# A change to a kernel

A Trainium2 kernel in Tile. Each change is traced through the code before it is run; then its result is given, and at the end why.

## The inputs

From the reference program:

~~~python
kernel_name = 'mk_flamingo_gated_d2_seqx_r2_5f9576'
~~~

The reference program's inputs, by name, type and shape:

~~~text
x: float32 [8, 100, 512]
ctx_1024: float32 [8, 722, 512]
mask_BxS2_ik0: int32 [8, 722]
g_xattn: float32 [2]
g_ffn: float32 [2]
L0_xattn_Wq: float32 [512, 512]
L0_xattn_bq: float32 [512]
L0_xattn_Wk: float32 [512, 512]
L0_xattn_bk: float32 [512]
L0_xattn_Wv: float32 [512, 512]
L0_xattn_bv: float32 [512]
L0_ffn_w1_w: float32 [2048, 512]
L0_ffn_w1_s: float32 [2048]
L0_ffn_w2_w: float32 [2048, 512]
L0_ffn_w2_s: float32 [2048]
L0_ffn_h1_w: float32 [2048, 2048]
L0_ffn_h1_s: float32 [2048]
L0_ffn_h2_w: float32 [2048, 2048]
L0_ffn_h2_s: float32 [2048]
L0_ffn_w3_w: float32 [512, 2048]
L0_ffn_w3_s: float32 [512]
L1_xattn_Wq: float32 [512, 512]
L1_xattn_bq: float32 [512]
L1_xattn_Wk: float32 [512, 512]
L1_xattn_bk: float32 [512]
L1_xattn_Wv: float32 [512, 512]
L1_xattn_bv: float32 [512]
L1_xattn_Wo: float32 [512, 512]
L1_xattn_bo: float32 [512]
L1_ffn_w_gate: float32 [2048, 512]
L1_ffn_w_up: float32 [2048, 512]
L1_ffn_w_down: float32 [512, 2048]
~~~

## The kernel

This version passes the check below. Parts that the changes do not touch are left out, as marked.

~~~python
import math
from contextlib import ExitStack
import concourse.bass as bass
import concourse.tile as tile
from concourse import mybir
from concourse._compat import with_exitstack
from concourse.masks import make_identity
F32 = mybir.dt.float32
F32R = mybir.dt.float32r
BF16 = mybir.dt.bfloat16
FP8 = mybir.dt.float8e4
I32 = mybir.dt.int32
U16 = mybir.dt.uint16
AF = mybir.ActivationFunctionType
ALU = mybir.AluOpType
AX = mybir.AxisListType
PSUM = bass.MemoryType.PSUM
ET = mybir.EngineType
ORDERED = {ET.PE, ET.DVE, ET.Activation, ET.Pool, ET.SP}
B, S, D = 8, 100, 512
SK = 722
H, W = 16, 32
T = B * S
P = 128
KC = D // P
HID = 2048
HC = HID // P
HALF = SK // 2
PARTS = [(0, 384), (384, SK - 384)]
KEYS = [(c * P, min(P, SK - c * P)) for c in range((SK + P - 1) // P)]
NK = len(KEYS)
TH, BH = T // 2, B // 2
EPS = 1e-5
MASK_C = 10000.0
MAGIC = 12582912.0
LOWEST = -3.0e38
MM = 1.0 / 600
def flow(tc: tile.TileContext, a: dict, out: bass.AP, verdict):
    nc = tc.nc
    short = verdict is not None
    top = ExitStack()
    top.enter_context(tc.manual_schedule(engines=ORDERED))
    def pool(es, name, bufs=1, side="left", **kw):
        name = name if short else name + "_all"
        return es.enter_context(
            tc.tile_pool(name=name, bufs=bufs, side=side, reuse_waits="tile", **kw)
        )
    const = pool(top, "const")
    small = pool(top, "small", 4)
    rows = pool(top, "rows", 2)
    kv_even = pool(top, "kv_even")
    wts = pool(top, "wts", 4)
    xts = pool(top, "xts")
    ps_sc = pool(top, "ps_sc", 4, space=PSUM)
    ps_p = pool(top, "ps_p", 2, space=PSUM)
    ps_t = pool(top, "ps_t", 2, space=PSUM)
    rooms = {}
    def load(name, shape, tag, home=const, src=None):
        t = home.tile(shape, F32, tag=tag, name=tag)
        nc.sync.dma_start(t, a[name] if src is None else src)
        return t
    def weights(src, shape, name):
        t = wts.tile(shape, F32, tag="w", name=name)
        nc.sync.dma_start(t, src)
        return t
    def four(tag, dtype=F32):
        return [xts.tile([P, TH], dtype, tag=f"{tag}{c}", name=f"{tag}{c}") for c in range(KC)]
    state = {"fill": iter(()), "owed": 0.0}
    def take(us):
        state["owed"] += us
        while state["owed"] > 0:
            spent = next(state["fill"], None)
            if spent is None:
                state["owed"] = 0.0
                return
            state["owed"] -= spent
    def refill(made):
        state["fill"] = made
        state["owed"] = 0.0
    mv = const.tile([S, B, 2], F32, tag="mv", name="mv")
    def ln_stats(b):
        st = small.tile([S, 6], F32, tag="st", name="st")
        nc.vector.bn_stats(st, x[:, b, :])
        nc.vector.bn_aggr(mv[:, b, :], st)
    def ln_rstd(b0, b1):
        n = b1 - b0
        v = small.tile([S, n], F32, tag="ln_v", name="ln_v")
        nc.vector.tensor_scalar_add(v, mv[:, b0:b1, 1], EPS)
        r = small.tile([S, n], F32, tag="ln_r", name="ln_r")
        nc.gpsimd.tensor_tensor(r, v, root[:, :n], ALU.pow)
        u = small.tile([S, n], F32, tag="ln_u", name="ln_u")
# ... lines 92 to 94 left out
        rstd = small.tile([S, n], F32, tag="ln_rstd", name="ln_rstd")
        nc.vector.tensor_mul(rstd, r, u)
        return rstd
    def ln_apply(dst, b, rstd):
        nc.vector.tensor_scalar(dst, x[:, b, :], mv[:, b, 0:1], rstd, ALU.subtract, ALU.mult)
    def ln_turned(h):
        rstd = ln_rstd(h * BH, (h + 1) * BH)
        def normal(i):
            xn = rows.tile([S, D], F32, tag="row", name="xn")
            ln_apply(xn, h * BH + i, rstd[:, i : i + 1])
            return xn
        xn = normal(0)
        yield None, None
        for i in range(BH):
            pt = ps_t.tile([P, KC, S], F32, tag="pst", name="ps_xn")
# ... lines 110 to 115 left out
    def load_ctx(i, part):
        k0, kn = PARTS[part]
        t = rooms["ctx"].tile([P, KC, PARTS[0][1]], F32, tag="ctxT", name=f"ctxT{i}_{part}")
        nc.sync.dma_start(t[:, :, :kn], a["ctxT"][i % B][:, :, k0 : k0 + kn])
        ctx_tiles[i, part] = t
    def projections(i, wk, wv, bk, more):
        home = rooms["kv_odd"] if i % 2 else kv_even
        kT = home.tile([P, KC, SK], F32, tag="kT", name=f"kT{i}")
        v = home.tile([P, NK, D], F32, tag="v", name=f"v{i}")
        if more:
            load_ctx(i + 1, 0)
        def make():
            for part, (k0, kn) in enumerate(PARTS):
                cT = ctx_tiles.pop((i, part))
                for oc in range(KC):
                    ps = ps_p.tile([P, 512], F32, tag="ps", name="ps_k")
                    for c in range(KC):
                        nc.tensor.matmul(
                            ps[:, :kn],
                            wk[:, c, oc * P : (oc + 1) * P],
                            cT[:, c, :kn],
                            start=(c == 0),
                            stop=(c == KC - 1),
                        )
                        if c == KC - 1:
                            nc.scalar.activation(
                                kT[:, oc, k0 : k0 + kn],
                                ps[:, :kn],
                                AF.Identity,
                                bias=bk[:, oc : oc + 1],
                            )
                        yield kn * MM
                for kc, (r0, rn) in enumerate(KEYS):
                    if not k0 <= r0 < k0 + kn:
                        continue
                    ps = ps_p.tile([P, 512], F32, tag="ps", name="ps_v")
                    for c in range(KC):
                        nc.tensor.matmul(
                            ps[:rn, :],
                            cT[:, c, r0 - k0 : r0 - k0 + rn],
                            wv[:, c, :],
                            start=(c == 0),
                            stop=(c == KC - 1),
                        )
                        if c == KC - 1:
                            nc.vector.tensor_copy(v[:rn, kc, :], ps[:rn, :])
                        yield D * MM
                if more and part == 0:
                    load_ctx(i + 1, 1)
        return kT, v, make()
    def queries(h, wq, bq, xT, dst):
        for cols, pt in ln_turned(h):
            if pt is not None:
                for c in range(KC):
                    nc.vector.tensor_copy(xT[c][:, cols], pt[:, c, :])
            yield
        for oc in range(KC):
            ps = ps_t.tile([P, 512], F32, tag="pst", name="ps_q")
            for c in range(KC):
                nc.tensor.matmul(
                    ps[:, :TH],
                    wq[:, c, oc * P : (oc + 1) * P],
                    xT[c],
                    start=(c == 0),
                    stop=(c == KC - 1),
                )
            nc.vector.tensor_scalar(
                dst[oc], ps[:, :TH], bq[:, oc : oc + 1], 1.0 / math.sqrt(W), ALU.add, ALU.mult
            )
            yield
    def turned_room():
        return [
            rooms["pT"].tile([P, TH], F32, tag="pT", name="xT", bufs=6) for _ in range(KC)
        ]
    def attention(layer, kv, follow, qT, bias_of, between, wo, bv, bo, pick):
        gate = tg[:S, layer : layer + 1]
        def scores(b, oc, h, kT, bias, ps, m2):
# ... lines 193 to 195 left out
            for j in range(4):
                rs = slice(j * W, (j + 1) * W)
                t = ps_sc.tile([P, 512], F32, tag="sc", name="sc")
# ... lines 199 to 217 left out
        def exponents(oc, ps, m2, sums):
            negm = small.tile([S, 4], F32, tag="negm", name="negm")
# ... lines 220 to 230 left out
        def turn(ps, c, vector):
            k0, kn = KEYS[c]
            bank = ps_t.tile([P, 512], F32, tag="pst", name="ps_pT")
            pt = bank[:, : 4 * S].rearrange("p (j s) -> p j s", j=4)
            for j in range(4):
                nc.tensor.transpose(pt[:kn, j, :], ps[j][:, k0 : k0 + kn], ident[:S, :S])
            sb = rooms["pT"].tile([P, 4, S], F32, tag="pT", name="pT", bufs=6)
            if vector and c % 2 == 0:
                nc.vector.tensor_copy(sb[:kn], pt[:kn])
            else:
                nc.scalar.copy(sb[:kn], pt[:kn])
            return sb, bank[:, 4 * S : 5 * S]
        def values(oc, v, pT, o, oT):
            for c, (k0, kn) in enumerate(KEYS):
                for j in range(4):
                    cols = slice((4 * oc + j) * W, (4 * oc + j + 1) * W)
                    nc.tensor.matmul(
                        o[j * W : (j + 1) * W, :],
                        v[:kn, c, cols],
                        pT[c][:kn, j, :],
                        start=(c == 0),
                        stop=(c == NK - 1),
                    )
            nc.vector.tensor_copy(oT[:, oc, :], o)
        def finish(b, oT, sums):
            rinv = small.tile([S, H], F32, tag="rinv", name="rinv")
            nc.vector.reciprocal(rinv, sums)
            yield
            if wo is None:
                pt = ps_t.tile([P, 512], F32, tag="pst", name="ps_ob")
# ... lines 261 to 263 left out
                t = rows.tile([S, D], F32, tag="row", name="t")
# ... lines 265 to 271 left out
            else:
                pr = ps_t.tile([P, 512], F32, tag="pst", name="ps_rT")
                nc.tensor.transpose(pr[:H, :S], rinv, ident[:S, :S])
                yield
                rT = small.tile([H, S], F32, tag="rT", name="rT")
                nc.vector.tensor_copy(rT, pr[:H, :S])
                yield
                pt = ps_t.tile([P, KC, S], F32, tag="pst", name="ps_r")
# ... lines 280 to 284 left out
                ps = ps_t.tile([P, 512], F32, tag="pst", name="ps_wo")
                for c in range(KC):
                    nc.tensor.matmul(
                        ps[:S, :], oT[:, c, :], wo[:, c, :], start=(c == 0), stop=(c == KC - 1)
                    )
                yield
                t = rows.tile([S, D], F32, tag="row", name="t")
                nc.vector.tensor_add(t, ps[:S, :], bo)
            yield
            nc.vector.scalar_tensor_tensor(x[:, b, :], t, gate, x[:, b, :], ALU.mult, ALU.add)
            ln_stats(b)
        held = None
        exps = ending = iter(())
        def settle():
            b0, oc0, v0, ps0, oT0, sums0 = held
            vector = layer == 0 or b0 < B - 1
            got = []
            for c in range(NK):
                got.append(turn(ps0, c, vector))
                take(0.74)
                if c in (0, 2, 4):
                    next(exps, None)
            values(oc0, v0, [g[0] for g in got], got[NK - 2][1], oT0)
            if oc0 < KC - 1:
                return iter(())
            end = finish(b0, oT0, sums0)
            next(end)
            return end
        nxt = kv
        for b in range(B):
            for _ in state["fill"]:
                pass
            kT, v = nxt[:2]
            nxt = follow(b)
            refill(nxt[2])
            bias = bias_of(b)
            sums = small.tile([S, H], F32, tag="sums", name="sums")
            oT = rooms["oT"].tile([P, KC, S], F32, tag="oT", name="oT")
            for oc in range(KC):
                ps = [rooms["p"].tile([S, SK], F32, tag="p", name="p") for _ in range(4)]
                m2 = small.tile([S, 4, 2], F32, tag="m2", name="m2")
                scores(b, oc, 0, kT, bias, ps, m2)
                for i in range(5):
                    next(exps, None)
                    take(0.66)
                    if i:
                        next(ending, None)
                for _ in exps:
                    pass
                scores(b, oc, 1, kT, bias, ps, m2)
                exps = exponents(oc, ps, m2, sums)
                for _ in range(3):
                    take(0.73)
                    next(ending, None)
                for _ in ending:
                    pass
                next(exps)
                between(b, oc)
                if held is not None:
                    ending = settle()
                held = (b, oc, v, ps, oT, sums)
        def last():
            for _ in exps:
                yield
            take(1.5)
            for _ in settle():
                yield
        return last()
    WT = F32R if short else F32
    COST = TH / 2400 * (1 if short else 4) + 0.016
    def block(src, shape, name):
        w = wts.tile(shape, WT, tag="w", name=name)
        nc.gpsimd.dma_start(w, src)
        return w
    def split(two, cols, src):
        if short:
            nc.scalar.copy(two[0][:, cols], src)
            nc.vector.tensor_sub(two[1][:, cols], src, two[0][:, cols].bitcast(F32))
        else:
            nc.scalar.copy(two[0][:, cols], src)
    HI_LO = (("xa", "xc"), ("xb", "xa")) if short else (("xa",), ("xb",))
    def normalised(h, tags):
        xs = list(zip(*[four(t, WT) for t in tags]))
        for cols, pt in ln_turned(h):
            if pt is not None:
                for c in range(KC):
                    split(xs[c], cols, pt[:, c, :])
            yield xs
    def product(acc, w, ins):
        for c, two in enumerate(ins):
            for k, part in enumerate(two):
                nc.tensor.matmul(
                    acc[:, :TH],
                    w[:, c, :],
                    part,
                    start=(c == 0 and k == 0),
                    stop=(c == len(ins) - 1 and k == len(two) - 1),
                )
                if (c, k) < (len(ins) - 1, len(two) - 1):
                    yield COST
    def feed_forward(hf, xs, sets, early_work, side_work, before_down, after_down):
        everything = slice(0, TH)
        def parts(home, oc):
            tags = ("hi", "lo") if short else ("hi",)
            return [
                home(oc).tile([P, TH], WT, tag=f"{t}{oc}", name=f"{t}{oc}") for t in tags
            ]
        h = []
        for op in range(HC // 2):
            w = block(a["w12"][op], [P, 2, 2, KC, P], "w12")
            for j in range(2):
                oc = 2 * op + j
                acc = []
                for m in range(2):
                    acc.append(ps_sc.tile([P, 512], F32, tag="sc", name="ps_h"))
                    yield from product(acc[m], w[:, m, j, :, :], xs)
                    if m == 0:
                        g = rows.tile([P, TH], F32, tag="g", name="g")
# ... lines 403 to 406 left out
                nc.vector.scalar_tensor_tensor(
                    g, acc[1][:, :TH], scales["w2_s"][:, oc : oc + 1], g, ALU.mult, ALU.mult
                )
                two = parts(sets[0], oc)
                split(two, everything, g)
                h.append(two)
                yield COST
        for layer, m in enumerate(("h1", "h2")):
            outs = []
            for oc in range(HC):
                w = block(a[m + "_w"][oc], [P, HC, P], m)
                acc = ps_sc.tile([P, 512], F32, tag="sc", name="ps_h")
                yield from product(acc, w, h)
                g = rows.tile([P, TH], F32, tag="g", name="g")
                nc.scalar.activation(
                    g, acc[:, :TH], AF.Gelu, scale=scales[m + "_s"][:, oc : oc + 1]
                )
                two = parts(sets[1 + layer], oc)
                split(two, everything, g)
                outs.append(two)
                next((early_work, side_work)[layer], None)
                yield COST
            h = outs
            for _ in (early_work, side_work)[layer]:
                pass
        before_down()
        yT = four("xc")
        for oc in range(KC):
            w = wts.tile([P, HC // KC, KC, P], WT, tag="w", name="w3")
            for q in range(HC // KC):
                nc.gpsimd.dma_start(w[:, q], a["w3_w"][q][:, :, oc * P : (oc + 1) * P])
            acc = ps_sc.tile([P, 512], F32, tag="sc", name="ps_w3")
            yield from product(acc, w.rearrange("p q c o -> p (q c) o"), h)
            nc.scalar.activation(yT[oc], acc[:, :TH], AF.Identity, scale=s3g[:, oc : oc + 1])
            yield COST
        after_down()
        for i in range(BH):
            pt = ps_t.tile([P, 512], F32, tag="pst", name="ps_y")
            for oc in range(KC):
                nc.tensor.transpose(
                    pt[:S, oc * P : (oc + 1) * P], yT[oc][:, i * S : (i + 1) * S], ident
                )
            yield 0.34
            b = hf * BH + i
            nc.vector.tensor_add(x[:, b, :], x[:, b, :], pt[:S, :])
            ln_stats(b)
    def inspections():
        blocks = [a["w12"][i].rearrange("p a b c d -> p (a b c d)") for i in range(HC // 2)]
        blocks += [a[m][i].rearrange("p a b -> p (a b)") for m in ("h1_w", "h2_w") for i in range(HC)]
        blocks += [a["w3_w"][i].rearrange("p a b -> p (a b)") for i in range(HC // KC)]
        n = HID // 2
        blocks = [src[:, h * n : (h + 1) * n] for src in blocks for h in range(2)]
        home = rooms["seen"]
        seen = home.tile([P, n], I32, tag="seen", name="seen")
        part = home.tile([P, n], I32, tag="part", name="part")
        nc.gpsimd.memset(seen, 0)
        def fetch(src):
            w = home.tile([P, n], F32, tag="w_seen", name="w_seen", bufs=2)
            nc.gpsimd.dma_start(w, src)
            return w
        w_next = fetch(blocks[0])
        for i in range(len(blocks)):
            w = w_next
            if i + 1 < len(blocks):
                w_next = fetch(blocks[i + 1])
            low = w.bitcast(U16).rearrange("p (n two) -> p n two", two=2)[:, :, 0]
            nc.gpsimd.tensor_copy(part, low)
            nc.gpsimd.tensor_tensor(seen, seen, part, ALU.add)
            yield
        worst = small.tile([P, 1], F32, tag="worst", name="worst")
        nc.vector.reduce_max(worst, seen, axis=AX.X)
        pt = ps_t.tile([P, 512], F32, tag="pst", name="ps_seen")
        nc.tensor.transpose(pt[:1, :P], worst, ident)
        most = small.tile([1, 1], F32, tag="most", name="most")
        nc.vector.reduce_max(most, pt[:1, :P], axis=AX.X)
        nc.vector.tensor_scalar_min(verdict, most, 1.0)
        yield
    quant = {}
    def mean_weights():
        for name in ("w_gate", "w_up", "w_down"):
            sums8 = small.tile([P, 8], F32, tag="w_sums", name="w_sums")
            for q in range(4):
                w = weights(a[name][q], [P, HID], name)
                yield
                for h in range(2):
                    cols = slice(h * HID // 2, (h + 1) * HID // 2)
                    i = 2 * q + h
                    nc.scalar.activation(
                        w[:, cols], w[:, cols], AF.Abs, accum_out=sums8[:, i : i + 1]
                    )
            yield
            row = small.tile([P, 1], F32, tag="w_row", name="w_row")
            nc.vector.reduce_sum(row, sums8, axis=AX.X)
            tot = ps_t.tile([P, 512], F32, tag="pst", name="ps_mean")
            nc.tensor.matmul(tot[:, 0:1], ones, row, start=True, stop=True)
            mean = const.tile([P, 1], F32, tag=name + "_m", name=name + "_m")
            nc.vector.tensor_scalar(mean, tot[:, 0:1], 1.0 / (D * HID), 1e-5, ALU.mult, ALU.max)
            inv = const.tile([P, 1], F32, tag=name + "_i", name=name + "_i")
            nc.vector.reciprocal(inv, mean)
            quant[name] = mean, inv
    def quantise_weights():
        for name in ("w_gate", "w_up", "w_down"):
            wq = rooms["q"].tile([P, 4, HID], FP8, tag=name, name=name + "_q")
            quant[name] += (wq,)
            for q in range(4):
                w = weights(a[name][q], [P, HID], name)
                yield
                nc.gpsimd.tensor_scalar(w, w, quant[name][1], MAGIC, ALU.mult, ALU.add)
                nc.gpsimd.tensor_scalar(w, w, MAGIC, -1.0, ALU.subtract, ALU.max)
                nc.gpsimd.tensor_scalar_min(w, w, 1.0)
                nc.gpsimd.tensor_copy(wq[:, q, :], w, saturate=False)
        mg, mu, md = (quant[name][0] for name in ("w_gate", "w_up", "w_down"))
        k = [const.tile([P, 1], F32, tag=f"q_k{i}", name=f"q_k{i}") for i in range(3)]
        nc.vector.tensor_scalar_mul(k[0], mg, 0.5 / 127.0)
        nc.vector.tensor_scalar(k[1], mu, k[0], 1.0 / 127.0, ALU.mult, ALU.mult)
        nc.vector.tensor_scalar(k[2], md, tg[:, 3:4], 1.0 / 127.0, ALU.mult, ALU.mult)
        quant["k"] = k
    factors = const.tile([S, B, 3], F32, tag="factors", name="factors")
    turned_rows = {}
    def quantised_tokens(b0, b1):
        for b in range(b0, b1):
            k = quant["k"]
            rstd = ln_rstd(b, b + 1)
            xn = rows.tile([S, D], F32, tag="row", name="xn4")
            ln_apply(xn, b, rstd)
            am = small.tile([S, 1], F32, tag="q_am", name="q_am")
            nc.vector.reduce_max(am, xn, axis=AX.X, apply_absolute_value=True)
            nc.vector.tensor_scalar_max(am, am, 1e-5)
            s = small.tile([S, 1], F32, tag="q_s", name="q_s")
            nc.vector.reciprocal(s, am)
            nc.vector.tensor_scalar_mul(s, s, 127.0)
            nc.vector.tensor_scalar(xn, xn, s, MAGIC, ALU.mult, ALU.add)
            xq = rows.tile([S, D], BF16, tag="g", name="xq")
            nc.vector.tensor_scalar(xq, xn, MAGIC, 127.0, ALU.subtract, ALU.min)
            f = factors[:, b, :]
            nc.vector.tensor_mul(f[:, 0:1], am, k[0][:S])
            nc.vector.tensor_scalar(f[:, 1:2], am, am, k[1][:S], ALU.mult, ALU.mult)
            nc.vector.tensor_scalar_mul(f[:, 2:3], f[:, 1:2], 127.0)
            yield
            pt = ps_t.tile([P, 8, S], BF16, tag="pst", name="ps_xq")
            for c in range(KC):
                nc.tensor.transpose(pt[:, c, :], xq[:, c * P : (c + 1) * P], ident_bf[:S, :S])
            if b // 2 not in turned_rows:
                turned_rows[b // 2] = xts.tile(
                    [P, 2, KC, S], BF16, tag=f"xb{b // 2}", name="xqT"
                )
            nc.scalar.copy(turned_rows[b // 2][:, b % 2], pt[:, :KC, :])
    def hidden_rows(b):
        xqT = turned_rows[b // 2][:, b % 2]
        h = wts.tile([S, HID], F32, tag="w", name="hid")
        m4 = small.tile([S, 4], F32, tag="q_m4", name="q_m4")
        for oc in range(HID // 512):
            cols = slice(oc * 512, (oc + 1) * 512)
            acc = []
            for name, home, tag in (("w_gate", ps_sc, "sc"), ("w_up", ps_p, "ps")):
                ps = home.tile([P, 512], F32, tag=tag, name="ps_gu")
                acc.append(ps)
                for c in range(KC):
                    nc.tensor.matmul(
                        ps[:S, :],
                        xqT[:, c, :],
                        quant[name][2][:, c, cols],
                        start=(c == 0),
                        stop=(c == KC - 1),
# ... lines 571 to 573 left out
                if len(acc) == 1:
                    g = rows.tile([S, 512], F32, tag="row", name="g4")
                    nc.scalar.activation(g, ps[:S, :], AF.Tanh, scale=factors[:, b, 0:1])
                    yield STEP
            nc.vector.scalar_tensor_tensor(g, g, 1.0, acc[0][:S, :], ALU.add, ALU.mult)
            nc.vector.tensor_mul(h[:, cols], g, acc[1][:S, :])
            nc.vector.reduce_max(
                m4[:, oc : oc + 1], h[:, cols], axis=AX.X, apply_absolute_value=True
            )
            yield STEP
        return h, m4
    STEP = D / 2400 + 0.002
    def quantised_hidden(b, h, m4, engine):
        am = small.tile([S, 1], F32, tag="q_am", name="q_am")
        nc.vector.reduce_max(am, m4, axis=AX.X)
        nc.vector.tensor_scalar(am, am, factors[:, b, 1:2], 1e-5, ALU.mult, ALU.max)
        s = small.tile([S, 1], F32, tag="q_s", name="q_s")
        nc.vector.reciprocal(s, am)
        nc.vector.tensor_mul(s, s, factors[:, b, 2:3])
        fd = small.tile([S, 1], F32, tag="fd", name="fd")
        nc.vector.tensor_mul(fd, am, quant["k"][2][:S])
        hq = rooms["q2"].tile([S, HID], BF16, tag="hq", name="hq", bufs=2)
        engine.tensor_scalar(h, h, s, MAGIC, ALU.mult, ALU.add)
        engine.tensor_scalar(hq, h, MAGIC, 127.0, ALU.subtract, ALU.min)
        return hq, fd
    def down_rows(b, hq, fd):
        hqT = rooms["q2"].tile([P, HC, S], BF16, tag="hqT", name="hqT", bufs=2)
        for q in range(2):
            pt = ps_t.tile([P, 8, S], BF16, tag="pst", name="ps_hq")
            for c in range(8):
                k = q * 8 + c
                nc.tensor.transpose(pt[:, c, :], hq[:, k * P : (k + 1) * P], ident_bf[:S, :S])
            nc.scalar.copy(hqT[:, q * 8 : (q + 1) * 8, :], pt)
            yield 0.5
        ps = ps_p.tile([P, 512], F32, tag="ps", name="ps_down")
        for c in range(HC):
            nc.tensor.matmul(
                ps[:S, :],
                hqT[:, c, :],
                quant["w_down"][2][:, c // KC, (c % KC) * D : (c % KC + 1) * D],
                start=(c == 0),
                stop=(c == HC - 1),
            )
            if c < HC - 1:
                yield STEP
        y = rows.tile([S, D], F32, tag="row", name="y4")
        nc.vector.scalar_tensor_tensor(y, ps[:S, :], fd, x[:, b, :], ALU.mult, ALU.add)
        nc.sync.dma_start(out[b], y)
        yield STEP
    def ffn_quantised():
        held = None
        for b in range(B - 1):
            h, m4 = yield from hidden_rows(b)
            now = quantised_hidden(b, h, m4, nc.gpsimd)
            if held is not None:
                yield from down_rows(b - 1, *held)
            held = now
        yield from down_rows(B - 2, *held)
    left, right = ExitStack(), ExitStack()
    if short:
        rooms["seen"] = pool(left, "seen")
    masks = pool(left, "masks", 2)
    rooms["ctx"] = pool(left, "ctx0", 3)
    rooms["kv_odd"] = pool(right, "kv_odd0", side="right")
    rooms["p"] = pool(right, "p0", 8, side="right")
    rooms["pT"] = pool(right, "pT0", side="right")
    rooms["oT"] = pool(right, "oT0", 2, side="right")
    wk = weights(a["L0_Wk"], [P, KC, D], "wk0")
    load_ctx(0, 0)
    wv = weights(a["L0_Wv"], [P, KC, D], "wv0")
    load_ctx(0, 1)
    x = const.tile([S, B, D], F32, tag="x", name="x")
    nc.sync.dma_start(x, a["x"])
    wq = weights(a["L0_Wq"], [P, KC, D], "wq0")
    bk = load("L0_bk", [P, KC], "bk0")
    bq = load("L0_bq", [P, KC], "bq0")
    bv = load(None, [S, D], "brow", const, a["L0_bv"].partition_broadcast(S))
    gates = const.tile([P, 4], F32, tag="gates", name="gates")
    nc.sync.dma_start(gates[:, 0:2], a["g_xattn"].partition_broadcast(P))
    nc.sync.dma_start(gates[:, 2:4], a["g_ffn"].partition_broadcast(P))
    ident = const.tile([P, P], F32, tag="ident", name="ident")
    make_identity(nc, ident)
    ident_bf = const.tile([P, P], BF16, tag="ident_bf", name="ident_bf")
    nc.vector.tensor_copy(ident_bf, ident)
    ones = const.tile([P, P], F32, tag="ones", name="ones")
    nc.vector.memset(ones, 1.0)
    zero = const.tile([S, 1], F32, tag="zero", name="zero")
    nc.vector.memset(zero, 0.0)
    root = const.tile([S, BH], F32, tag="root", name="root")
    nc.vector.memset(root, -0.5)
    tg = const.tile([P, 4], F32, tag="tg", name="tg")
# ... lines 665 to 667 left out
    def mask_bias(b):
        mf = masks.tile([S, SK], F32, tag="mask", name="mask")
        mi = mf.bitcast(I32)
        nc.sync.dma_start(mi, a["mask"][b : b + 1, :].partition_broadcast(S))
        nc.vector.tensor_copy(mf, mi)
        mm = small.tile([S, 1], F32, tag="mask_m", name="mask_m")
        nc.vector.reduce_max(mm, mf, axis=AX.X)
        nc.vector.tensor_scalar(mf, mf, mm, MASK_C, ALU.subtract, ALU.mult)
        return mf
    inspected = inspections() if short else iter(())
    biases = {}
    kv = projections(0, wk, wv, bk, True)
    refill(kv[2])
    take(9.0)
    qT = [four("xa"), four("xb")]
    for h in range(2):
        for _ in queries(h, wq, bq, turned_room(), qT[h]):
            take(1.6)
    biases[0] = mask_bias(0)
    wk1 = weights(a["L1_Wk"], [P, KC, D], "wk1")
    bk1 = load("L1_bk", [P, KC], "bk1")
    later = {}
    def follow0(b):
        if b + 1 < B:
            return projections(b + 1, wk, wv, bk, True)
        later["kv"] = projections(B, later["wk"], later["wv"], bk1, False)
        return later["kv"]
    entering = iter(())
    def between0(b, oc):
        nonlocal entering
        for _ in range(3):
            next(inspected, None)
        if oc == 1 and b + 1 < B:
            biases[b + 1] = mask_bias(b + 1)
        if b == 0 and oc == 1:
            later["wk"] = wk1
            later["wv"] = weights(a["L1_Wv"], [P, KC, D], "wv1")
        if (b, oc) == (B - 2, KC - 1):
            entering = normalised(0, HI_LO[0])
        if (b, oc) >= (B - 2, KC - 1):
            later["xs"] = next(entering)
    ending = attention(0, kv, follow0, qT, lambda b: biases[b], between0, None, bv, None, None)
    for _ in inspected:
        pass
    for _ in state["fill"]:
        pass
    left.close()
    scales = {k: load(k, [P, HC], k) for k in ("w1_s", "w2_s", "h1_s", "h2_s")}
    s3g = load(None, [P, KC], "s3", const, a["w3_s"].rearrange("o (c p) -> p (o c)", p=P))
    nc.vector.tensor_scalar_mul(s3g, s3g, tg[:, 2:3])
    homes = {(1, 0): pool(left, "hidden1a")}
    def home_1(oc):
        return homes[1, 2 * oc // HC]
    def home_2(oc):
        return homes[2, 0]
    def nothing():
        pass
    def second_tokens():
        for later["xs"] in normalised(1, HI_LO[1]):
            yield
    refill(
        feed_forward(
            0,
            later["xs"],
            (home_1, home_2, home_1),
            mean_weights(),
            second_tokens(),
            nothing,
            nothing,
        )
    )
    for _ in ending:
        take(1.1)
    right.close()
    homes[1, 1] = pool(left, "hidden1b")
    homes[2, 0] = pool(right, "hidden2", side="right")
    for _ in state["fill"]:
        pass
    second = {}
    def second_queries():
        wq = weights(a["L1_Wq"], [P, KC, D], "wq1")
        bq = load("L1_bq", [P, KC], "bq1")
        second["q"] = wq, bq
        second["qT"] = [four("xb")]
        yield from queries(0, wq, bq, four("xc"), second["qT"][0])
    def make_room():
        left.close()
        rooms["p"] = pool(left, "p1", 8)
        rooms["ctx"] = pool(ctx1, "ctx1", 3)
        for part in range(2):
            load_ctx(B + 1, part)
        second["wk"] = weights(a["L1_Wk"], [P, KC, D], "wk1")
        second["wv"] = weights(a["L1_Wv"], [P, KC, D], "wv1")
    def make_more_room():
        right.close()
        rooms["kv_odd"] = pool(right, "kv_odd1", side="right")
        rooms["pT"] = pool(right, "pT1", side="right")
        rooms["oT"] = pool(right, "oT1", 2, side="right")
        rooms["q"] = pool(right, "q", side="right")
    ctx1 = ExitStack()
    refill(
        feed_forward(
            1,
            later["xs"],
            (home_2, home_1, home_2),
            iter(()),
            second_queries(),
            make_room,
            make_more_room,
        )
    )
    for _ in state["fill"]:
        pass
    wo = weights(a["L1_Wo"], [P, KC, D], "wo1")
    bv = rows.tile([S, D], F32, tag="row", name="bv1")
    nc.sync.dma_start(bv, a["L1_bv"].partition_broadcast(S))
    bo = load(None, [S, D], "brow", const, a["L1_bo"].partition_broadcast(S))
    pick = []
    def output_bias():
        for g in range(2):
            t = xts.tile([H, 2, 4, W], F32, tag=f"xc{g}", name="pick")
            nc.vector.tensor_copy(
                t,
                ident[:H, g * 8 : (g + 1) * 8]
                .rearrange("p (c j) -> p c j", c=2)
                .unsqueeze(3)
                .to_broadcast([H, 2, 4, W]),
            )
            pick.append(t)
        pt = ps_t.tile([P, KC, S], F32, tag="pst", name="ps_bvT")
        for c in range(KC):
            nc.tensor.transpose(pt[:, c, :], bv[:, c * P : (c + 1) * P], ident[:S, :S])
        bvr = rooms["pT"].tile([P, KC, S], F32, tag="pT", name="bvr", bufs=6)
        nc.vector.tensor_copy(bvr, pt)
        take(0.7)
        ps = ps_t.tile([P, 512], F32, tag="pst", name="ps_bv")
        for c in range(KC):
            nc.tensor.matmul(
                ps[:S, :], bvr[:, c, :], wo[:, c, :], start=(c == 0), stop=(c == KC - 1)
            )
        nc.vector.tensor_add(bo, ps[:S, :], bo)
    def follow1(b):
        if b + 1 < B:
            return projections(B + b + 1, second["wk"], second["wv"], bk1, b + 2 < B)
        ctx1.close()
        rooms["q2"] = pool(left, "q2")
        return None, None, ffn_quantised()
    quantised = quantise_weights()
    def between1(b, oc):
        if (b, oc) == (0, 0):
            second["qT"].append(four("xa"))
            for _ in queries(1, *second["q"], turned_room(), second["qT"][1]):
                take(0.7)
            output_bias()
            return
        next(quantised, None)
        if (b, oc) in turning:
            next(turned, None)
    turning = {(4, 0), (4, 1), (4, 2), (4, 3), (5, 2), (6, 2), (7, 2), (7, 3)}
    turned = quantised_tokens(0, B - 1)
    ending = attention(
# ... lines 829 to 831 left out
        second["qT"],
        lambda b: zero.to_broadcast([S, SK]),
        between1,
        wo,
        None,
        bo,
        pick,
    )
    for _ in ending:
        take(1.1)
    for _ in quantised_tokens(B - 1, B):
# ... lines 843 to 845 left out
    while True:
        try:
            next(made)
            take(0.1)
        except StopIteration as end:
# ... lines 851 to 853 left out
    for _ in state["fill"]:
        pass
    for _ in down_rows(B - 1, hq, fd):
        pass
    for es in (left, right, top):
        es.close()
@with_exitstack
def flamingo_gated(ctx: ExitStack, tc: tile.TileContext, a: dict, out: bass.AP):
    nc = tc.nc
    keep = ctx.enter_context(tc.tile_pool(name="verdict", bufs=1))
    verdict = keep.tile([1, 1], I32, tag="verdict", name="verdict")
    flow(tc, a, out, verdict)
    general = nc.values_load(verdict[0:1, 0:1], min_val=0, max_val=1)
    with tc.If(general == 1):
        flow(tc, a, out, None)
def _layout(i):
    import numpy as np
    def square(w):
        return w.T.reshape(KC, P, D).transpose(1, 0, 2)
    def column(v):
        return v.reshape(-1, P).T
    def row(v):
        return v.reshape(1, -1)
    def paired(w):
        return w.reshape(HC // 2, 2, P, KC, P).transpose(0, 4, 1, 3, 2)
    def hidden(w):
        return w.reshape(HC, P, HC, P).transpose(0, 3, 2, 1)
    def back(w):
        return w.T.reshape(HC // KC, KC, P, D).transpose(0, 2, 1, 3)
    r = {
        "x": i["x"].transpose(1, 0, 2),
        "ctxT": i["ctx_1024"].transpose(0, 2, 1).reshape(B, KC, P, SK).transpose(0, 2, 1, 3),
        "mask": i["mask_BxS2_ik0"],
        "g_xattn": row(i["g_xattn"]),
        "g_ffn": row(i["g_ffn"]),
        "w12": np.stack([paired(i["L0_ffn_w1_w"]), paired(i["L0_ffn_w2_w"])], axis=2),
        "h1_w": hidden(i["L0_ffn_h1_w"]),
        "h2_w": hidden(i["L0_ffn_h2_w"]),
        "w3_w": back(i["L0_ffn_w3_w"]),
        "w3_s": row(i["L0_ffn_w3_s"]),
        "L1_Wo": square(i["L1_xattn_Wo"]),
# ... lines 895 to 901 left out
    for layer in ("L0", "L1"):
# ... lines 903 to 908 left out
def kernel(**inputs):
# ... lines 910 to 915 left out
    for name, v in laid.items():
        arrays[f"in_{name}"] = v
        args[name] = nc.dram_tensor(
            f"in_{name}", v.shape, mybir.dt.from_np(v.dtype), kind="ExternalInput"
        ).ap()
    out = nc.dram_tensor("out_0", (B, S, D), F32, kind="ExternalOutput").ap()
# ... lines 922 to 926 left out
~~~

## The check

Each version is built for the chip and then run in the instruction-level simulator with its race detector on. The run must end, and the outputs must be finite and agree with the reference within bounds. A version can fail by a data race, a semaphore race, a deadlock, NaN or inf, wrong values, a read of memory that it has not written, or a refusal by the build. The simulator fills memory that was never written with NaN and refuses most reads of bytes that still belong to an earlier tile. Tile gives a tile its slot at its first write; tiles of one tag take their slots in the order in which the code first writes them, while other ready work may be reordered; a deadlock over slots is found when the kernel is built. The race detector takes semaphore waits and drains, with what follows from them, as order. Queue order serves between TensorE's matmuls and transposes, except in the row-tile case below; on another engine it does not order a compute instruction's write after an earlier compute instruction's read, whatever the distance. It also counts as data races, when nothing orders them, two engines on one PSUM bank and 32-partition quadrant, reads included; two matmuls from different row tiles of one tiling mode into one bank and quadrant; and two Pool instructions in which different Q7 cores both read or both write the same 16 partitions, the cores being counted from each operand's start partition. A wait on an engine's compute instruction covers its earlier compute instructions. Most reads of SBUF or PSUM bytes last written under another tensor's name are refused, padding included.

## Change 1, to the kernel above

~~~diff
--- before.py
+++ after.py
@@ -351,11 +351,35 @@
                 yield
         return last()
     WT = F32R if short else F32
+    LOOKS = 4
     COST = TH / 2400 * (1 if short else 4) + 0.016
-    def block(src, shape, name):
-        w = wts.tile(shape, WT, tag="w", name=name)
-        nc.gpsimd.dma_start(w, src)
+    def block(loads, shape, name, seen):
+        if seen is None:
+            w = wts.tile(shape, WT, tag="w", name=name)
+            for dst, src in loads(w):
+                nc.gpsimd.dma_start(dst, src)
+            return w
+        raw = wts.tile(shape, F32, tag="w", name=name)
+        for dst, src in loads(raw):
+            nc.sync.dma_start(dst, src)
+        w = wts.tile(shape, F32R, tag="w", name=name + "_r")
+        axes = " ".join("abcd"[: len(shape) - 1])
+        flat = f"p {axes} -> p ({axes})"
+        nc.gpsimd.tensor_copy(w.rearrange(flat), raw.rearrange(flat))
+        bits = raw.bitcast(I32).rearrange(flat)
+        n = HID // LOOKS
+        for i in range(LOOKS):
+            nc.vector.tensor_tensor(seen, seen, bits[:, i * n : (i + 1) * n], ALU.bitwise_or)
         return w
+    def judge(seen):
+        nc.vector.tensor_scalar(seen, seen, 0xFFF, None, ALU.bitwise_and)
+        worst = small.tile([P, 1], F32, tag="worst", name="worst")
+        nc.vector.reduce_max(worst, seen, axis=AX.X)
+        pt = ps_t.tile([P, 512], F32, tag="pst", name="ps_seen")
+        nc.tensor.transpose(pt[:1, :P], worst, ident)
+        most = small.tile([1, 1], F32, tag="most", name="most")
+        nc.vector.reduce_max(most, pt[:1, :P], axis=AX.X)
+        nc.vector.tensor_scalar_min(verdict, most, 1.0)
     def split(two, cols, src):
         if short:
             nc.scalar.copy(two[0][:, cols], src)
@@ -382,7 +406,11 @@
                 )
                 if (c, k) < (len(ins) - 1, len(two) - 1):
                     yield COST
-    def feed_forward(hf, xs, sets, early_work, side_work, before_down, after_down):
+    def feed_forward(hf, xs, sets, side_work, before_down, after_down):
+        seen = None
+        if short and hf == 0:
+            seen = sets[0](0).tile([P, HID // LOOKS], I32, tag="seen", name="seen")
+            nc.vector.memset(seen, 0)
         everything = slice(0, TH)
         def parts(home, oc):
             tags = ("hi", "lo") if short else ("hi",)
@@ -391,7 +419,7 @@
             ]
         h = []
         for op in range(HC // 2):
-            w = block(a["w12"][op], [P, 2, 2, KC, P], "w12")
+            w = block(lambda t: [(t, a["w12"][op])], [P, 2, 2, KC, P], "w12", seen)
             for j in range(2):
                 oc = 2 * op + j
                 acc = []
@@ -414,7 +442,7 @@
         for layer, m in enumerate(("h1", "h2")):
             outs = []
             for oc in range(HC):
-                w = block(a[m + "_w"][oc], [P, HC, P], m)
+                w = block(lambda t: [(t, a[m + "_w"][oc])], [P, HC, P], m, seen)
                 acc = ps_sc.tile([P, 512], F32, tag="sc", name="ps_h")
                 yield from product(acc, w, h)
                 g = rows.tile([P, TH], F32, tag="g", name="g")
@@ -424,22 +452,29 @@
                 two = parts(sets[1 + layer], oc)
                 split(two, everything, g)
                 outs.append(two)
-                next((early_work, side_work)[layer], None)
+                if layer == 1:
+                    next(side_work, None)
                 yield COST
             h = outs
-            for _ in (early_work, side_work)[layer]:
-                pass
+        for _ in side_work:
+            pass
         before_down()
         yT = four("xc")
         for oc in range(KC):
-            w = wts.tile([P, HC // KC, KC, P], WT, tag="w", name="w3")
-            for q in range(HC // KC):
-                nc.gpsimd.dma_start(w[:, q], a["w3_w"][q][:, :, oc * P : (oc + 1) * P])
+            cols = slice(oc * P, (oc + 1) * P)
+            w = block(
+                lambda t: [(t[:, q], a["w3_w"][q][:, :, cols]) for q in range(HC // KC)],
+                [P, HC // KC, KC, P],
+                "w3",
+                seen,
+            )
             acc = ps_sc.tile([P, 512], F32, tag="sc", name="ps_w3")
             yield from product(acc, w.rearrange("p q c o -> p (q c) o"), h)
             nc.scalar.activation(yT[oc], acc[:, :TH], AF.Identity, scale=s3g[:, oc : oc + 1])
             yield COST
         after_down()
+        if seen is not None:
+            judge(seen)
         for i in range(BH):
             pt = ps_t.tile([P, 512], F32, tag="pst", name="ps_y")
             for oc in range(KC):
@@ -450,77 +485,64 @@
             b = hf * BH + i
             nc.vector.tensor_add(x[:, b, :], x[:, b, :], pt[:S, :])
             ln_stats(b)
-    def inspections():
-        blocks = [a["w12"][i].rearrange("p a b c d -> p (a b c d)") for i in range(HC // 2)]
-        blocks += [a[m][i].rearrange("p a b -> p (a b)") for m in ("h1_w", "h2_w") for i in range(HC)]
-        blocks += [a["w3_w"][i].rearrange("p a b -> p (a b)") for i in range(HC // KC)]
-        n = HID // 2
-        blocks = [src[:, h * n : (h + 1) * n] for src in blocks for h in range(2)]
-        home = rooms["seen"]
-        seen = home.tile([P, n], I32, tag="seen", name="seen")
-        part = home.tile([P, n], I32, tag="part", name="part")
-        nc.gpsimd.memset(seen, 0)
-        def fetch(src):
-            w = home.tile([P, n], F32, tag="w_seen", name="w_seen", bufs=2)
-            nc.gpsimd.dma_start(w, src)
-            return w
-        w_next = fetch(blocks[0])
-        for i in range(len(blocks)):
-            w = w_next
-            if i + 1 < len(blocks):
-                w_next = fetch(blocks[i + 1])
-            low = w.bitcast(U16).rearrange("p (n two) -> p n two", two=2)[:, :, 0]
-            nc.gpsimd.tensor_copy(part, low)
-            nc.gpsimd.tensor_tensor(seen, seen, part, ALU.add)
-            yield
-        worst = small.tile([P, 1], F32, tag="worst", name="worst")
-        nc.vector.reduce_max(worst, seen, axis=AX.X)
-        pt = ps_t.tile([P, 512], F32, tag="pst", name="ps_seen")
-        nc.tensor.transpose(pt[:1, :P], worst, ident)
-        most = small.tile([1, 1], F32, tag="most", name="most")
-        nc.vector.reduce_max(most, pt[:1, :P], axis=AX.X)
-        nc.vector.tensor_scalar_min(verdict, most, 1.0)
-        yield
     quant = {}
-    def mean_weights():
-        for name in ("w_gate", "w_up", "w_down"):
-            sums8 = small.tile([P, 8], F32, tag="w_sums", name="w_sums")
-            for q in range(4):
-                w = weights(a[name][q], [P, HID], name)
-                yield
-                for h in range(2):
-                    cols = slice(h * HID // 2, (h + 1) * HID // 2)
-                    i = 2 * q + h
-                    nc.scalar.activation(
-                        w[:, cols], w[:, cols], AF.Abs, accum_out=sums8[:, i : i + 1]
-                    )
-            yield
+    STAGE = 342
+    def stages(name):
+        where = [(q, c0, min(STAGE, HID - c0)) for q in range(4) for c0 in range(0, HID, STAGE)]
+        def fetch(i):
+            q, c0, n = where[i]
+            t = xts.tile([P, STAGE], F32, tag=f"xc{i % 2}", name="w_stage")
+            nc.sync.dma_start(t[:, :n], a[name][q][:, c0 : c0 + n])
+            return t[:, :n], i, q, slice(c0, c0 + n)
+        coming = fetch(0)
+        for i in range(len(where)):
+            now = coming
+            if i + 1 < len(where):
+                coming = fetch(i + 1)
+            yield now
+    NAMES = ("w_gate", "w_up", "w_down")
+    dram = top.enter_context(
+        tc.tile_pool(name="dram" if short else "dram_all", bufs=1, space=bass.MemoryType.DRAM)
+    )
+    def quantise_weights():
+        for name in NAMES:
+            n = 4 * -(-HID // STAGE)
+            sums = small.tile([P, n], F32, tag="w_sums", name="w_sums")
+            for w, i, q, cols in stages(name):
+                nc.scalar.activation(w, w, AF.Abs, accum_out=sums[:, i : i + 1])
+                yield
             row = small.tile([P, 1], F32, tag="w_row", name="w_row")
-            nc.vector.reduce_sum(row, sums8, axis=AX.X)
+            nc.vector.reduce_sum(row, sums, axis=AX.X)
             tot = ps_t.tile([P, 512], F32, tag="pst", name="ps_mean")
             nc.tensor.matmul(tot[:, 0:1], ones, row, start=True, stop=True)
             mean = const.tile([P, 1], F32, tag=name + "_m", name=name + "_m")
             nc.vector.tensor_scalar(mean, tot[:, 0:1], 1.0 / (D * HID), 1e-5, ALU.mult, ALU.max)
             inv = const.tile([P, 1], F32, tag=name + "_i", name=name + "_i")
             nc.vector.reciprocal(inv, mean)
-            quant[name] = mean, inv
-    def quantise_weights():
-        for name in ("w_gate", "w_up", "w_down"):
-            wq = rooms["q"].tile([P, 4, HID], FP8, tag=name, name=name + "_q")
-            quant[name] += (wq,)
-            for q in range(4):
-                w = weights(a[name][q], [P, HID], name)
-                yield
-                nc.gpsimd.tensor_scalar(w, w, quant[name][1], MAGIC, ALU.mult, ALU.add)
-                nc.gpsimd.tensor_scalar(w, w, MAGIC, -1.0, ALU.subtract, ALU.max)
-                nc.gpsimd.tensor_scalar_min(w, w, 1.0)
-                nc.gpsimd.tensor_copy(wq[:, q, :], w, saturate=False)
-        mg, mu, md = (quant[name][0] for name in ("w_gate", "w_up", "w_down"))
+            wq = dram.tile([P, 4, HID], FP8, tag=name, name=name + "_dram")
+            quant[name] = mean, inv, wq
+        mg, mu, md = (quant[name][0] for name in NAMES)
         k = [const.tile([P, 1], F32, tag=f"q_k{i}", name=f"q_k{i}") for i in range(3)]
         nc.vector.tensor_scalar_mul(k[0], mg, 0.5 / 127.0)
         nc.vector.tensor_scalar(k[1], mu, k[0], 1.0 / 127.0, ALU.mult, ALU.mult)
         nc.vector.tensor_scalar(k[2], md, tg[:, 3:4], 1.0 / 127.0, ALU.mult, ALU.mult)
         quant["k"] = k
+        for name in NAMES:
+            _, inv, wq = quant[name]
+            for w, i, q, cols in stages(name):
+                nc.gpsimd.tensor_scalar(w, w, inv, MAGIC, ALU.mult, ALU.add)
+                nc.gpsimd.tensor_scalar(w, w, MAGIC, -1.0, ALU.subtract, ALU.max)
+                nc.gpsimd.tensor_scalar_min(w, w, 1.0)
+                t = xts.tile([P, STAGE], FP8, tag=f"xc{2 + i % 2}", name="wq_stage")
+                t = t[:, : cols.stop - cols.start]
+                nc.gpsimd.tensor_copy(t, w, saturate=False)
+                nc.sync.dma_start(wq[:, q, cols], t)
+                yield
+    def fetch_quantised():
+        for name in NAMES:
+            t = rooms["q"].tile([P, 4, HID], FP8, tag=name, name=name + "_q")
+            nc.sync.dma_start(t, quant[name][2])
+            quant[name] = quant[name][:2] + (t,)
     factors = const.tile([S, B, 3], F32, tag="factors", name="factors")
     turned_rows = {}
     def quantised_tokens(b0, b1):
@@ -630,8 +652,6 @@
             held = now
         yield from down_rows(B - 2, *held)
     left, right = ExitStack(), ExitStack()
-    if short:
-        rooms["seen"] = pool(left, "seen")
     masks = pool(left, "masks", 2)
     rooms["ctx"] = pool(left, "ctx0", 3)
     rooms["kv_odd"] = pool(right, "kv_odd0", side="right")
@@ -674,7 +694,7 @@
         nc.vector.reduce_max(mm, mf, axis=AX.X)
         nc.vector.tensor_scalar(mf, mf, mm, MASK_C, ALU.subtract, ALU.mult)
         return mf
-    inspected = inspections() if short else iter(())
+    quantised = quantise_weights()
     biases = {}
     kv = projections(0, wk, wv, bk, True)
     refill(kv[2])
@@ -695,20 +715,20 @@
     entering = iter(())
     def between0(b, oc):
         nonlocal entering
-        for _ in range(3):
-            next(inspected, None)
+        for _ in range(6):
+            next(quantised, None)
         if oc == 1 and b + 1 < B:
             biases[b + 1] = mask_bias(b + 1)
         if b == 0 and oc == 1:
             later["wk"] = wk1
             later["wv"] = weights(a["L1_Wv"], [P, KC, D], "wv1")
         if (b, oc) == (B - 2, KC - 1):
+            for _ in quantised:
+                pass
             entering = normalised(0, HI_LO[0])
         if (b, oc) >= (B - 2, KC - 1):
             later["xs"] = next(entering)
     ending = attention(0, kv, follow0, qT, lambda b: biases[b], between0, None, bv, None, None)
-    for _ in inspected:
-        pass
     for _ in state["fill"]:
         pass
     left.close()
@@ -730,7 +750,6 @@
             0,
             later["xs"],
             (home_1, home_2, home_1),
-            mean_weights(),
             second_tokens(),
             nothing,
             nothing,
@@ -770,7 +789,6 @@
             1,
             later["xs"],
             (home_2, home_1, home_2),
-            iter(()),
             second_queries(),
             make_room,
             make_more_room,
@@ -812,15 +830,14 @@
         ctx1.close()
         rooms["q2"] = pool(left, "q2")
         return None, None, ffn_quantised()
-    quantised = quantise_weights()
     def between1(b, oc):
         if (b, oc) == (0, 0):
             second["qT"].append(four("xa"))
             for _ in queries(1, *second["q"], turned_room(), second["qT"][1]):
                 take(0.7)
             output_bias()
+            fetch_quantised()
             return
-        next(quantised, None)
         if (b, oc) in turning:
             next(turned, None)
     turning = {(4, 0), (4, 1), (4, 2), (4, 3), (5, 2), (6, 2), (7, 2), (7, 3)}
~~~

### Trace

1. Hunks in order.
- `block` now takes `loads` and `seen`. With `seen` it takes two `wts` "w" slots (`raw` F32, `w` F32R), one sync DMA set, one Pool copy and four DVE ORs.
- `judge` is new: DVE mask and max, a PE transpose in a "pst" bank, then `verdict`.
- `feed_forward` drops `early_work` and gains `seen` [P,512] I32 in `sets[0](0)`. w12, h1, h2 and w3 go through `block`.
- `inspections` and its pool go.
- `mean_weights` is merged into `quantise_weights`, which streams [P,342] stages through tags xc0 to xc3 and writes FP8 to a DRAM pool. `fetch_quantised` brings that back.
- `between0` drives `quantised` six steps at a time; `between1` calls `fetch_quantised`.

2. Shapes in `block`. For w12, `len(shape) - 1` is 4, giving "p a b c d -> p (a b c d)". For h1 and h2 it is 2, and for w3 it is 3. Each flattens to 2048 elements. With `n = HID // LOOKS` = 512, the slices are 0:512, 512:1024 and so on to 1536:2048, so every word is ORed. The lambdas over `op`, `oc`, `m` and `cols` run inside `block` at once, so no late index is read.

3. Slots of "w" (4). Trip 0 takes raw0 and w0, trip 1 raw1 and w1, and trip 2 needs raw0's slot. Are all of raw0's readers issued by then? The Pool copy and the four ORs are issued inside `block`. The slot w0 takes is freed by the matmuls of `yield from product(...)`, issued before the next `block`. Does an older weight still hold a slot? wk1 and wv1 serve `projections(B, ...)`, which `for _ in state["fill"]: pass` drains before the first `feed_forward` starts. With hf == 1, `seen` is None and each block takes one slot, as before, so wq1 still has room. No cycle is formed.

4. Operands. The sync DMA goes F32 to F32, so no cast falls on HWDGE; the rounding moved to `nc.gpsimd.tensor_copy(w..., raw...)` in SBUF. The ORs read `seen` and `bits`, both I32, both from partition 0, so the quadrant hazard of the Trainium skill's VectorE page does not arise. The same skill's page on DVE scalar operands says that AND and OR are exact on the 32-bit lane and that an immediate is a raw pattern there, so `0xFFF` masks as meant. If the mask were read otherwise, extra set bits would only send the kernel into `flow(tc, a, out, None)`, while missed ones could matter.

5. Does F32R lose anything when the verdict is 0? The old test asked for the low 16 bits to be zero; the new one asks for 12. The copy's rounding width is not in the printed lines. The mask is at least consistent with a format that drops the low 12 bits, and nothing shown makes a weight both pass the mask and change in the copy. The activations are still split into high and low parts.

6. `seen` is written by `nc.vector.memset(seen, 0)` before the first OR. Home (1,0) exists when the generator first runs. `judge` runs before hf 0's final additions, long before `left.close()` in `make_room`. `worst` is at most 4095, and `verdict` is written before `values_load`. The transpose writes row 0 of a "pst" bank, and `reduce_max` reads only `pt[:1, :P]`.

7. Stages. `range(0, 2048, 342)` gives 6 pieces, five of 342 and one of 338, times 4 is 24. `n = 4 * -(-HID // STAGE)` is 24, so every column of `sums` is written. First trips: fetch(0) into xc0, fetch(1) into xc1, then item 0 is consumed; fetch(2) reuses xc0 after item 0's reader is issued. A middle trip i=11 reads xc1 while fetch(12) fills xc0. At i=23 there is no further fetch; the next name's fetch(0) takes xc0, whose reader was item 22. The last piece is sliced to 338 on load, in compute and in the FP8 store, so no padding is read.

8. Tag conflicts on xc. Layer 0 holds only xa and xb for `qT`. The next xc users are `normalised(0, HI_LO[0])` at (6, 3), preceded by `for _ in quantised: pass`. There are 144 yields; 27 earlier calls of six give 162 steps, so the generator has ended already. "xc2" at 342 bytes and "xc0" at 1368 fit the 1600 bytes of `four("xc")`.

9. PSUM: `ps_mean` is taken in `between0`. Is a "pst" bank still held there? `for _ in ending: pass` runs before `between(b, oc)`, and `settle()` after it, so the finish generator holds none. `tot` is read by DVE straight after its matmul.

10. DRAM: each `wq[:, q, cols]` is written by 24 DMAs covering 4 x 2048 columns. `fetch_quantised` reads the whole tile at (0, 0) of layer 1. The Trainium skill's DMA page says that one queue does not order a read after a write; the wait must come from Tile, which tracks the accesses of a pool tile and emits semaphores. The reader uses the same tile object, `quant[name][2]`. `rooms["q"]` was opened in `make_more_room`, and `hidden_rows` runs after the replacement of `quant[name]`. `quant["k"]` exists before `quantised_tokens`, and `tg` is set up before attention starts.

11. Space while both hidden sets are open. Hidden1a 25600 + 2048, hidden1b 25600, hidden2 51200: 104448. wts 32768, kv_even 23840, xts 19200, rows 7296: 83104. const is 19712 in large tiles, 416 in `mv`, `factors` and scales, about 576 in small ones padded to 32: 20704. small, 1120 per set by the printed tags, four sets: 4480; `verdict` 32. The total is 212768 against about 212,800 (about 208 KiB). Left-out lines could add a small tag, so this is tight; the printed names fit. Earlier, layer 0 lost the 16 KiB of the `seen` pool.

12. Removed waits. The old inspection fetches and `mean_weights` carried only their own waits. `side_work` is still drained before `before_down()`, so `later["xs"]` and `second["qT"]` are complete for their readers.

13. The riskiest new accesses are the DRAM round trip, closed by the shared tile handle in `nc.sync.dma_start(t, quant[name][2])`, and the space total, which the printed names keep just under the limit. No fault is certain on any schedule; the forecast is that the version passes, with a build refusal over space the main doubt.

Verdict before the run: it passes the check (chance of passing: 75 in 100).

### Result

The version passed the check.

## Why change 1 passed

A near version deadlocked:

~~~text
DeadlockException: Deadlock detected!
Tile w3_r_9725 (needed by I-9726, InstTensorCopy from kernel.py::365) is waiting for a slot of tag 'w' of pool 'wts' (bufs=4); all of that tag's slots are held by w3_9720, wk1_9712, wq1_8965, wv1_9714.
If the tiles on a line above must be live at the same time, raise bufs= for their tag or give some of them another tag.
  line 937, in kernel: with tile.TileContext(nc) as tc:
~~~

From that version to this one:

~~~diff
--- before.py
+++ after.py
@@ -355,18 +355,20 @@
     COST = TH / 2400 * (1 if short else 4) + 0.016
     def block(loads, shape, name, seen):
+        if seen is None:
+            w = wts.tile(shape, WT, tag="w", name=name)
+            for dst, src in loads(w):
+                nc.gpsimd.dma_start(dst, src)
+            return w
         raw = wts.tile(shape, F32, tag="w", name=name)
         for dst, src in loads(raw):
             nc.sync.dma_start(dst, src)
-        if not short:
-            return raw
         w = wts.tile(shape, F32R, tag="w", name=name + "_r")
         axes = " ".join("abcd"[: len(shape) - 1])
         flat = f"p {axes} -> p ({axes})"
         nc.gpsimd.tensor_copy(w.rearrange(flat), raw.rearrange(flat))
-        if seen is not None:
-            bits = raw.bitcast(I32).rearrange(flat)
-            n = HID // LOOKS
-            for i in range(LOOKS):
-                nc.vector.tensor_tensor(seen, seen, bits[:, i * n : (i + 1) * n], ALU.bitwise_or)
+        bits = raw.bitcast(I32).rearrange(flat)
+        n = HID // LOOKS
+        for i in range(LOOKS):
+            nc.vector.tensor_tensor(seen, seen, bits[:, i * n : (i + 1) * n], ALU.bitwise_or)
         return w
     def judge(seen):
~~~

The tightest point is the "w" tag of `wts`, which has four slots, during the second `feed_forward` (hf 1). There `second_queries` has loaded wq1, still needed by `queries(1, *second["q"], ...)` in `between1`. `make_room`, called as `before_down()`, then loads wk1 and wv1 for the layer 1 projections. Three slots are held before the first w3 block, so one is left.

In this version `if seen is None:` returns after a single `wts.tile`, and `seen` is made only under `if short and hf == 0:`. So a w3 block of hf 1 takes the fourth slot, loaded by `nc.gpsimd.dma_start`, and its matmuls free it for the next.

The near version returned early only under `if not short`, so in the short flow hf 1 also took `raw` and `w`. Its message shows that: w3, wk1, wq1 and wv1 hold all four slots, and w3_r, needed by the InstTensorCopy, waits. w3 is released only after that copy reads it, and each of the three weights still has a reader later in the code (wq1, already read by `queries(0, ...)`, is read again in `between1`), so the wait cannot end.

In hf 0 two slots per block are safe, because wk1 and wv1 there serve `projections(B, ...)`, drained before `refill(feed_forward(...))`. The deciding rule, four slots with each held until its last reader, comes from the message and the code.

The trace in hindsight. Step 3 decided it: "With hf == 1, `seen` is None and each block takes one slot". Its support is incomplete: it counts only wq1, while `make_room` also loads wk1 and wv1 before w3, so three slots are held and the block takes the last. Step 13 put the risk in the DRAM round trip and the space total, not here. Recounted, 144 yields against 162 steps and 212768 bytes against about 212,800 both hold. The pass settles the space doubt of step 11, which rested partly on left-out lines. On the F32R doubt of step 5 it shows only that the outputs stay within bounds on this check's inputs; it does not show which of the two flows gave them, or that the 12-bit mask matches the chip's rounding (not run).

To carry over. When a helper comes to take two slots of a shared tag instead of one, count at each of its call sites the tiles of that tag that still have later readers, including those loaded by a callback such as `make_room` just before the call.
